# First full kernel for a four-layer residual GNN: ten gather, combine and scatter passes over the edges, with node-side matmuls and layer norms, on hand-placed semaphores

A Trainium2 kernel in raw Bass, reviewed for correctness before it was run.

## The reference

~~~python
import numpy as np
import jax
import jax.numpy as jnp
def _softmax(x, axis=-1):
    return jax.nn.softmax(x, axis=axis)
def _gelu(x):
    return jax.nn.gelu(x, approximate=True)
def _silu(x):
    return jax.nn.silu(x)
def _sigmoid(x):
    return jax.nn.sigmoid(x)
def _layernorm(x, axis=-1, eps=1e-05):
    m = jnp.mean(x, axis=axis, keepdims=True)
    v = jnp.var(x, axis=axis, keepdims=True)
    return (x - m) / jnp.sqrt(v + eps)
def _scatter_add(tgt, idx, src, axis=0):
    return tgt.at[idx].add(src)
def _segment_sum(src, seg, n):
    return jax.ops.segment_sum(src, seg, n)
kernel_name = 'mk_gnn_resnorm_d4_gnn_r16_6fe312'
def setup_inputs(seed: int=0):
    np.random.seed(seed)
    _w = jnp.asarray
    def _rec_inputs():
        import jax
        import jax.numpy as jnp
        _gk = jax.random.key(seed)
        x = -0.0003713 + 1 * jax.random.normal(jax.random.fold_in(_gk, 1), (6250, 128), jnp.float32)
        _s = jax.random.randint(jax.random.fold_in(_gk, 2), (50000,), 0, 6250, jnp.int32)
        _d = jax.random.randint(jax.random.fold_in(_gk, 3), (50000,), 0, 6250, jnp.int32)
        _loop = jnp.arange(6250, dtype=jnp.int32)
        src = jnp.concatenate([_s, _d, _loop])
        dst = jnp.concatenate([_d, _s, _loop])
        _o = jnp.argsort(dst, stable=True)
        src = src[_o]
        dst = dst[_o]
        edge_attr_64 = 0.000135552 + 1.00015 * jax.random.normal(jax.random.fold_in(_gk, 12), (106250, 64), jnp.float32)
        return (x, src, dst, edge_attr_64)
    x, src, dst, edge_attr_64 = _rec_inputs()
    def _L0_gnn_setup():
        import jax, jax.numpy as jnp
        import numpy as np
        EPS = 0.0
        key = jax.random.key(seed)
        k_x, k_e, k_w1, k_w2 = jax.random.split(key, 4)
        N, E, D = (6250, 625000, 128)
        x = jax.random.normal(k_x, (N, D), dtype=jnp.float32)
        edge_index = jax.random.randint(k_e, (2, E), 0, N, dtype=jnp.int32)
        s = 1.0 / np.sqrt(D)
        W1 = jax.random.normal(k_w1, (D, D), dtype=jnp.float32) * s
        b1 = jnp.zeros((D,), dtype=jnp.float32)
        W2 = jax.random.normal(k_w2, (D, D), dtype=jnp.float32) * s
        b2 = jnp.zeros((D,), dtype=jnp.float32)
        return {'x': x, 'edge_index': edge_index, 'W1': W1, 'b1': b1, 'W2': W2, 'b2': b2}
    _L0_gnn_all = _L0_gnn_setup()
    _L0_gnn_in = {k: v for k, v in _L0_gnn_all.items() if k in ('W1', 'b1', 'W2', 'b2')}
    del _L0_gnn_all
    def _L1_gnn_setup():
        import jax, jax.numpy as jnp
        import numpy as np
        N = 3125
        E = 50000
        F_IN = 128
        HID = 128
        OUT = 128
        def _lin_init(key, fan_in, fan_out):
            s = 1.0 / np.sqrt(fan_in)
            kw, kb = jax.random.split(key)
            W = jax.random.uniform(kw, (fan_in, fan_out), minval=-s, maxval=s, dtype=jnp.float32)
            b = jax.random.uniform(kb, (fan_out,), minval=-s, maxval=s, dtype=jnp.float32)
            return (W, b)
        key = jax.random.key(seed)
        kx, ke, k1, k2, k3, k4 = jax.random.split(key, 6)
        x = jax.random.normal(kx, (N, F_IN), dtype=jnp.float32)
        edge_index = jax.random.randint(ke, (2, E), 0, N, dtype=jnp.int32)
        W1, b1 = _lin_init(k1, F_IN, HID)
        W2, b2 = _lin_init(k2, HID, HID)
        W3, b3 = _lin_init(k3, HID, HID)
        W4, b4 = _lin_init(k4, HID, OUT)
        return {'x': x, 'edge_index': edge_index, 'W1': W1, 'b1': b1, 'W2': W2, 'b2': b2, 'W3': W3, 'b3': b3, 'W4': W4, 'b4': b4}
    _L1_gnn_all = _L1_gnn_setup()
    _L1_gnn_in = {k: v for k, v in _L1_gnn_all.items() if k in ('W1', 'b1', 'W2', 'b2', 'W3', 'b3', 'W4', 'b4')}
    del _L1_gnn_all
    def _L2_gnn_setup():
        import jax, jax.numpy as jnp
        import numpy as np
        N_NODES = 3125
        N_EDGES = 50000
        NODE_DIM = 128
        EDGE_DIM = 64
        key = jax.random.key(seed)
        ks = jax.random.split(key, 9)
        src = jax.random.randint(ks[0], (N_EDGES,), 0, N_NODES)
        dst = jax.random.randint(ks[1], (N_EDGES,), 0, N_NODES)
        nfeat = jax.random.normal(ks[2], (N_NODES, NODE_DIM), dtype=jnp.float32)
        efeat = jax.random.normal(ks[3], (N_EDGES, EDGE_DIM), dtype=jnp.float32)
        Wn = jax.random.normal(ks[4], (NODE_DIM, NODE_DIM), dtype=jnp.float32) * NODE_DIM ** (-0.5)
        bn = jax.random.normal(ks[5], (NODE_DIM,), dtype=jnp.float32) * 0.02
        We = jax.random.normal(ks[6], (EDGE_DIM, NODE_DIM), dtype=jnp.float32) * EDGE_DIM ** (-0.5)
        be = jax.random.normal(ks[7], (NODE_DIM,), dtype=jnp.float32) * 0.02
        resid = jax.random.normal(ks[8], (1, NODE_DIM), dtype=jnp.float32) * 0.02
        return {'src': src, 'dst': dst, 'nfeat': nfeat, 'efeat': efeat, 'Wn': Wn, 'bn': bn, 'We': We, 'be': be, 'resid': resid}
    _L2_gnn_all = _L2_gnn_setup()
    _L2_gnn_in = {k: v for k, v in _L2_gnn_all.items() if k in ('Wn', 'bn', 'We', 'be', 'resid')}
    del _L2_gnn_all
    def _L3_gnn_setup():
        import jax, jax.numpy as jnp
        import numpy as np
        N_NODES = 3125
        N_EDGES = 50000
        D_IN = 128
        D_HID = 128
        def _sage_conv(x, src, dst, W_l, b_l, W_r, num_nodes):
            msgs = x[src]
            agg = jax.ops.segment_sum(msgs, dst, num_segments=num_nodes)
            cnt = jax.ops.segment_sum(jnp.ones((dst.shape[0], 1), x.dtype), dst, num_segments=num_nodes)
            agg = agg / jnp.maximum(cnt, 1.0)
            return agg @ W_l.T + b_l + x @ W_r.T
        key = jax.random.key(seed)
        ks = jax.random.split(key, 8)
        x = jax.random.normal(ks[0], (N_NODES, D_IN), dtype=jnp.float32)
        edge_index = jax.random.randint(ks[1], (2, N_EDGES), 0, N_NODES, dtype=jnp.int64)
        s0 = 1.0 / np.sqrt(D_IN)
        s1 = 1.0 / np.sqrt(D_HID)
        return {'x': x, 'edge_index': edge_index, 'W_l0': jax.random.uniform(ks[2], (D_HID, D_IN), jnp.float32, -s0, s0), 'b_l0': jnp.zeros((D_HID,), jnp.float32), 'W_r0': jax.random.uniform(ks[3], (D_HID, D_IN), jnp.float32, -s0, s0), 'W_l1': jax.random.uniform(ks[4], (D_HID, D_HID), jnp.float32, -s1, s1), 'b_l1': jnp.zeros((D_HID,), jnp.float32), 'W_r1': jax.random.uniform(ks[5], (D_HID, D_HID), jnp.float32, -s1, s1)}
    _L3_gnn_all = _L3_gnn_setup()
    _L3_gnn_in = {k: v for k, v in _L3_gnn_all.items() if k in ('W_l0', 'b_l0', 'W_r0', 'W_l1', 'b_l1', 'W_r1')}
    del _L3_gnn_all
    return {'x': x, 'src': src, 'dst': dst, 'edge_attr_64': edge_attr_64, 'L0_gnn_W1': _L0_gnn_in['W1'], 'L0_gnn_b1': _L0_gnn_in['b1'], 'L0_gnn_W2': _L0_gnn_in['W2'], 'L0_gnn_b2': _L0_gnn_in['b2'], 'L1_gnn_W1': _L1_gnn_in['W1'], 'L1_gnn_b1': _L1_gnn_in['b1'], 'L1_gnn_W2': _L1_gnn_in['W2'], 'L1_gnn_b2': _L1_gnn_in['b2'], 'L1_gnn_W3': _L1_gnn_in['W3'], 'L1_gnn_b3': _L1_gnn_in['b3'], 'L1_gnn_W4': _L1_gnn_in['W4'], 'L1_gnn_b4': _L1_gnn_in['b4'], 'L2_gnn_Wn': _L2_gnn_in['Wn'], 'L2_gnn_bn': _L2_gnn_in['bn'], 'L2_gnn_We': _L2_gnn_in['We'], 'L2_gnn_be': _L2_gnn_in['be'], 'L2_gnn_resid': _L2_gnn_in['resid'], 'L3_gnn_W_l0': _L3_gnn_in['W_l0'], 'L3_gnn_b_l0': _L3_gnn_in['b_l0'], 'L3_gnn_W_r0': _L3_gnn_in['W_r0'], 'L3_gnn_W_l1': _L3_gnn_in['W_l1'], 'L3_gnn_b_l1': _L3_gnn_in['b_l1'], 'L3_gnn_W_r1': _L3_gnn_in['W_r1']}
def reference(x, src, dst, edge_attr_64, L0_gnn_W1, L0_gnn_b1, L0_gnn_W2, L0_gnn_b2, L1_gnn_W1, L1_gnn_b1, L1_gnn_W2, L1_gnn_b2, L1_gnn_W3, L1_gnn_b3, L1_gnn_W4, L1_gnn_b4, L2_gnn_Wn, L2_gnn_bn, L2_gnn_We, L2_gnn_be, L2_gnn_resid, L3_gnn_W_l0, L3_gnn_b_l0, L3_gnn_W_r0, L3_gnn_W_l1, L3_gnn_b_l1, L3_gnn_W_r1):
    import jax
    import jax.numpy as jnp
    def _L0_gnn_ref(x, edge_index, W1, b1, W2, b2):
        import jax, jax.numpy as jnp
        import numpy as np
        EPS = 0.0
        src = edge_index[0]
        dst = edge_index[1]
        agg = jax.ops.segment_sum(x[src], dst, num_segments=x.shape[0])
        h = (1.0 + EPS) * x + agg
        h = jax.nn.relu(h @ W1.T + b1)
        h = h @ W2.T + b2
        return jax.nn.relu(h)
    def _L1_gnn_ref(x, edge_index, W1, b1, W2, b2, W3, b3, W4, b4):
        import jax, jax.numpy as jnp
        import numpy as np
        N = 3125
        E = 50000
        F_IN = 128
        HID = 128
        OUT = 128
        def _lin_init(key, fan_in, fan_out):
            s = 1.0 / np.sqrt(fan_in)
            kw, kb = jax.random.split(key)
            W = jax.random.uniform(kw, (fan_in, fan_out), minval=-s, maxval=s, dtype=jnp.float32)
            b = jax.random.uniform(kb, (fan_out,), minval=-s, maxval=s, dtype=jnp.float32)
            return (W, b)
        n = x.shape[0]
        loop = jnp.arange(n, dtype=edge_index.dtype)
        src = jnp.concatenate([edge_index[0], loop])
        dst = jnp.concatenate([edge_index[1], loop])
        deg = jax.ops.segment_sum(jnp.ones(src.shape[0], dtype=x.dtype), dst, num_segments=n)
        dinv = jnp.where(deg > 0, jax.lax.rsqrt(deg), 0.0)
        norm = dinv[src] * dinv[dst]
        def gcn_conv(h, W, b):
            h = h @ W
            msg = h[src] * norm[:, None]
            agg = jax.ops.segment_sum(msg, dst, num_segments=n)
            return agg + b
        h = jax.nn.relu(gcn_conv(x, W1, b1))
        h = jax.nn.relu(gcn_conv(h, W2, b2))
        h = jax.nn.relu(gcn_conv(h, W3, b3))
        return gcn_conv(h, W4, b4)
    def _L2_gnn_ref(src, dst, nfeat, efeat, Wn, bn, We, be, resid):
        import jax, jax.numpy as jnp
        import numpy as np
        N_NODES = 3125
        N_EDGES = 50000
        NODE_DIM = 128
        EDGE_DIM = 64
        N = nfeat.shape[0]
        in_deg = jax.ops.segment_sum(jnp.ones(src.shape[0], dtype=nfeat.dtype), dst, num_segments=N)
        degs = in_deg + 1.0
        norm = degs ** (-0.5)
        edge_norm = (norm[src] * norm[dst])[:, None]
        h = nfeat @ Wn + bn
        e = efeat @ We + be
        msg = edge_norm * (h[src] + e)
        agg = jax.ops.segment_sum(msg, dst, num_segments=N)
        residual = (h + resid) / degs[:, None]
        return agg + residual
    def _L3_gnn_ref(x, edge_index, W_l0, b_l0, W_r0, W_l1, b_l1, W_r1):
        import jax, jax.numpy as jnp
        import numpy as np
        N_NODES = 3125
        N_EDGES = 50000
        D_IN = 128
        D_HID = 128
        def _sage_conv(x, src, dst, W_l, b_l, W_r, num_nodes):
            msgs = x[src]
            agg = jax.ops.segment_sum(msgs, dst, num_segments=num_nodes)
            cnt = jax.ops.segment_sum(jnp.ones((dst.shape[0], 1), x.dtype), dst, num_segments=num_nodes)
            agg = agg / jnp.maximum(cnt, 1.0)
            return agg @ W_l.T + b_l + x @ W_r.T
        src, dst = (edge_index[0], edge_index[1])
        n = x.shape[0]
        h = _sage_conv(x, src, dst, W_l0, b_l0, W_r0, n)
        h = jax.nn.relu(h)
        out = _sage_conv(h, src, dst, W_l1, b_l1, W_r1, n)
        return out
    edge_index = jnp.stack([src, dst])
    x = _layernorm(x + _L0_gnn_ref(x, edge_index, L0_gnn_W1, L0_gnn_b1, L0_gnn_W2, L0_gnn_b2), axis=-1)
    x = _layernorm(x + _L1_gnn_ref(x, edge_index, L1_gnn_W1, L1_gnn_b1, L1_gnn_W2, L1_gnn_b2, L1_gnn_W3, L1_gnn_b3, L1_gnn_W4, L1_gnn_b4), axis=-1)
    x = _layernorm(x + _L2_gnn_ref(src, dst, x, edge_attr_64, L2_gnn_Wn, L2_gnn_bn, L2_gnn_We, L2_gnn_be, L2_gnn_resid), axis=-1)
    x = _layernorm(x + _L3_gnn_ref(x, edge_index, L3_gnn_W_l0, L3_gnn_b_l0, L3_gnn_W_r0, L3_gnn_W_l1, L3_gnn_b_l1, L3_gnn_W_r1), axis=-1)
    return x
_drawn_inputs = setup_inputs
def setup_inputs(seed=0):
    import zlib
    import numpy as np
    out = dict(_drawn_inputs(seed))
    spreads = {'L0_gnn_b1': (0.0, 0.329),
     'L0_gnn_b2': (0.0, 0.1),
     'L3_gnn_b_l0': (0.0, 0.1),
     'L3_gnn_b_l1': (0.0, 0.1)}
    factors = {'L1_gnn_W1': 5.358,
     'L1_gnn_b1': 8.0,
     'L1_gnn_W2': 3.099,
     'L1_gnn_b2': 5.254,
     'L1_gnn_W3': 2.693,
     'L2_gnn_be': 3.104,
     'L2_gnn_resid': 56.09,
     'L1_gnn_b3': 3.206,
     'L2_gnn_bn': 3.001}
    for name, (base, spread) in spreads.items():
        noise = np.random.default_rng([zlib.crc32(name.encode()), seed]).standard_normal(out[name].shape)
        drawn = base * np.exp(spread * noise) if base else spread * noise
        out[name] = jnp.asarray(drawn.astype(out[name].dtype))
    for name, factor in factors.items():
        out[name] = (out[name] * factor).astype(out[name].dtype)
    return out
~~~

## The kernel

A first version; none has passed the check yet.

The kernel keeps node features in SBUF and two DRAM tables, `Hd` (rows to gather) and `Gd` (running sums). It runs ten edge passes of 833 tiles of 128 edges: one for degrees, one for edge attributes, eight for the layers. In each tile, equal destinations are merged by an equality-matrix matmul, and only the first occurrence is scattered back; later ones get an out-of-range index. Between passes the sums are transposed, multiplied by the weights in PSUM, normalised on VectorE and written out as the next table.

~~~python
import concourse.bass as bass
from concourse import mybir
from contextlib import ExitStack
P = 128
def build(nc, a, out):
    fp32 = mybir.dt.float32
    i32 = mybir.dt.int32
    ALU = mybir.AluOpType
    ACT = mybir.ActivationFunctionType
    AX = mybir.AxisListType.X
    ds = bass.ds
    N, D = a["x"].shape
    E, DE = a["edge_attr_64"].shape
    NB = -(-N // P)
    NP = NB * P
    NTAIL = N - (NB - 1) * P
    J = 17
    GE = P * J
    NG = -(-E // GE)
    PTAIL = (E - (NG - 1) * GE) // J
    assert PTAIL * J == E - (NG - 1) * GE
    NT = NG * J
    PADNODE = NP - 1
    QB = 7
    NQ = NB // QB
    QN = QB * P
    UN = QN // 2
    EPS = 1e-5
    FAR = 1.0e6
    Hd = nc.dram_tensor("h_rows", (NP, D), fp32).ap()
    Gd = nc.dram_tensor("sum_rows", (NP, D), fp32).ap()
    Ed = nc.dram_tensor("attr_rows", (NP, D), fp32).ap()
    dinv_d = nc.dram_tensor("dinv_vec", (NP,), fp32).ap()
    rc_d = nc.dram_tensor("rc_vec", (NP,), fp32).ap()
    PASSES = ["cnt", "attr"] + list(range(8))
    SELF = [0, 1, 2, 3, 4]
    with ExitStack() as ctx:
        def sb(name, shape, dt=fp32):
            return ctx.enter_context(nc.sbuf_tensor(name, shape, dt))
        def sem(name):
            return ctx.enter_context(nc.semaphore(name))
        XN = sb("XN", [P, NP])
        HN = sb("HN", [P, NP])
        HR = sb("HR", [P, NP])
        AGN = sb("AGN", [P, NP])
        AT = sb("AT", [P, NP])
        TB = sb("TB", [P, NP])
        RB = sb("RB", [P, NP])
        T1 = sb("T1", [P, QN])
        ST = sb("ST", [P, QB, 6])
        MV = sb("MV", [P, QB, 2])
        VE = sb("VE", [P, QB])
        SD = sb("SD", [P, QB])
        RS = sb("RS", [P, QB])
        srcI = sb("srcI", [P, NT], i32)
        dstI = sb("dstI", [P, NT], i32)
        dstF = sb("dstF", [P, NT])
        ident = sb("ident", [P, P])
        ones = sb("ones", [P, P])
        zeros = sb("zeros", [P, P])
        low = sb("low", [P, P])
        WR = sb("WR", [P, 6, P])
        WT = sb("WT", [P, 6, P])
        WN = sb("WN", [P, 5, P])
        We2 = sb("We2", [P, P])
        BC = sb("BC", [P, 4])
        BR = sb("BR", [P, 7, P])
        CN = sb("CN", [P, NB])
        dinv = sb("dinv", [P, NB])
        rc = sb("rc", [P, NB])
        idg = sb("idg", [P, NB])
        c1 = sb("c1", [P, NB])
        c2 = sb("c2", [P, NB])
        SQ = sb("SQ", [P, NB])
        si = sb("si", [P, 1], i32)
        di = sb("di", [P, 1], i32)
        xi = sb("xi", [P, 1], i32)
        Dg = sb("Dg", [P, P])
        M = sb("M", [P, P])
        ML = sb("ML", [P, P])
        cl = sb("cl", [P, 1])
        far = sb("far", [P, 1])
        msg = sb("msg", [P, P])
        old = sb("old", [P, P])
        new = sb("new", [P, P])
        at = sb("at", [P, P])
        PS = ctx.enter_context(nc.psum_tensor("PS", [P, 4096], fp32))
        X, Y, Z = PS[:, 0:1024], PS[:, 1024:2048], PS[:, 2048:3072]
        PB, PC = PS[:, 3072:3072 + P], PS[:, 3584:3584 + P]
        s_w = sem("weights_loaded")
        s_cst = sem("constants_ready")
        s_idx = sem("indices_loaded")
        s_pad = sem("pads_set")
        s_dst = sem("dst_float")
        s_wt = sem("weights_transposed")
        s_wc = sem("weights_copied")
        s_x = sem("x_loaded")
        s_tab = {p: sem(f"tables_{p}") for p in PASSES}
        s_stage = {p: sem(f"staged_{p}") for p in PASSES}
        s_g = {p: sem(f"gathered_{p}") for p in PASSES}
        s_old = {p: sem(f"old_{p}") for p in PASSES}
        s_bc = {p: sem(f"dst_row_{p}") for p in PASSES}
        s_m = {p: sem(f"match_{p}") for p in PASSES}
        s_cmb = {p: sem(f"combined_{p}") for p in PASSES}
        s_new = {p: sem(f"new_{p}") for p in PASSES}
        s_sc = {p: sem(f"scattered_{p}") for p in PASSES}
        s_attr = sem("attr_tile")
        s_held = sem("held")
        s_scrap = sem("scrap")
        s_cn = sem("cnt_loaded")
        s_sq = sem("cnt_plus_one")
        s_sr = sem("cnt_root")
        s_deg = sem("degree_factors")
        s_dv = sem("factors_stored")
        s_rb = sem("factor_row_loaded")
        s_agn = sem("sums_loaded")
        s_ax = sem("sums_transposed")
        s_axf = sem("sums_transposed_free")
        s_at = sem("AT_ready")
        s_ea = sem("EA_ready")
        s_xf, s_xfree = sem("X_full"), sem("X_free")
        s_yf, s_yfree = sem("Y_full"), sem("Y_free")
        s_zf, s_zfree = sem("Z_full"), sem("Z_free")
        s_tb = sem("TB_ready")
        s_var = sem("variance")
        s_sd = sem("deviation")
        s_xn = sem("XN_ready")
        s_h = sem("H_ready")
        s_out = sem("stored")
        XU = dict(zip(range(9), [0, 7, 14, 14, 14, 14, 14, 14, 14]))
        YU = {0: 0, 1: 7, 2: 14, 3: 21, 4: 28, 5: 42, 6: 49, 7: 56}
        ZU = {4: 0, 5: 7, 6: 14}
        TU = {0: 0, 1: 7, 2: 14, 3: 21, 4: 28, 5: 35, 6: 42}
        LU = {0: 0, 4: 7, 5: 14, 7: 21}
        def agu(p):
            return 7 * p + (7 if p >= 4 else 0)
        block = ctx.enter_context(nc.Block())
        def tiles(eng, body):
            with eng.Fori(0, NG - 1) as g:
                with eng.Fori(0, J) as j:
                    body(g, j, g * J + j, P)
            with eng.Fori(0, J) as j:
                body(NG - 1, j, (NG - 1) * J + j, PTAIL)
        def rows(t):
            return t.rearrange("(b p) f -> p b f", p=P)
        def blk(t):
            return t[:, :].rearrange("p (b f) -> p b f", f=P)
        @block.sync
        def _(sp):
            for k, w in enumerate(["L0_gnn_W1", "L0_gnn_W2", "L3_gnn_W_l0", "L3_gnn_W_r0", "L3_gnn_W_l1", "L3_gnn_W_r1"]):
                sp.dma_start(WR[:, k, :], a[w][:, :]).then_inc(s_w, 16)
            for k, w in enumerate(["L1_gnn_W1", "L1_gnn_W2", "L1_gnn_W3", "L1_gnn_W4", "L2_gnn_Wn"]):
                sp.dma_start(WN[:, k, :], a[w][:, :]).then_inc(s_w, 16)
            for k in range(2):
                sp.dma_start(We2[DE * k:DE * k + DE, :], a["L2_gnn_We"][:, :]).then_inc(s_w, 16)
            with nc.allow_non_contiguous_dma(reason="a bias of 128 words on partitions"):
                for k, b in enumerate(["L0_gnn_b1", "L1_gnn_b1", "L1_gnn_b2", "L1_gnn_b3"]):
                    sp.dma_start(BC[:, k:k + 1], a[b].rearrange("(p o) -> p o", o=1)).then_inc(s_w, 16)
            for k, b in enumerate(["L0_gnn_b2", "L1_gnn_b4", "L2_gnn_bn", "L2_gnn_be", "L3_gnn_b_l0", "L3_gnn_b_l1"]):
                sp.dma_start(BR[:, k, :], a[b].partition_broadcast(P)).then_inc(s_w, 16)
            sp.dma_start(BR[:, 6, :], a["L2_gnn_resid"][0, :].partition_broadcast(P)).then_inc(s_w, 16)
            sp.wait_ge(s_pad, 1)
            for t, name in ((srcI, "src"), (dstI, "dst")):
                v = t[:, :].rearrange("p (g j) -> p g j", j=J)
                sp.dma_start(v[:, 0:NG - 1, :], a[name][0:(NG - 1) * GE].rearrange("(g p j) -> p g j", p=P, j=J)).then_inc(s_idx, 16)
                sp.dma_start(v[0:PTAIL, NG - 1, :], a[name][(NG - 1) * GE:E].rearrange("(p j) -> p j", j=J)).then_inc(s_idx, 16)
            sp.dma_start(blk(XN)[:, 0:NB - 1, :], rows(a["x"][0:(NB - 1) * P, :])).then_inc(s_x, 16)
            sp.dma_start(blk(XN)[0:NTAIL, NB - 1, :], a["x"][(NB - 1) * P:N, :]).then_inc(s_x, 16)
            def tables(p, h, g0):
                sp.dma_start(rows(Hd), h).then_inc(s_tab[p], 16)
                sp.dma_start(rows(Gd), g0).then_inc(s_tab[p], 16)
            flat = [P, NB, P]
            zero = zeros[:, :].unsqueeze(1).to_broadcast(flat)
            sp.wait_ge(s_cst, 1)
            tables("cnt", ones[:, :].unsqueeze(1).to_broadcast(flat), zero)
            sp.wait_ge(s_sc["cnt"], 16 * NT)
            with nc.allow_non_contiguous_dma(reason="one word of each row"):
                sp.dma_start(CN[:, :], rows(Gd)[:, :, 0]).then_inc(s_cn, 16)
            sp.wait_ge(s_cn, 16)
            sp.wait_ge(s_deg, 2)
            with nc.allow_non_contiguous_dma(reason="a word of each node"):
                sp.dma_start(dinv_d.rearrange("(b p) -> p b", p=P), dinv[:, :]).then_inc(s_dv, 16)
                sp.dma_start(rc_d.rearrange("(b p) -> p b", p=P), rc[:, :]).then_inc(s_dv, 16)
            sp.wait_ge(s_dv, 32)
            sp.dma_start(RB[:, :], dinv_d.partition_broadcast(P)).then_inc(s_rb, 16)
            def attr_tile(g, j, t, n):
                sp.wait_ge(s_held, t + 1)
                if n == P:
                    sp.dma_start(at[0:n, 0:DE], a["edge_attr_64"][ds(g * GE, GE), :].rearrange("(p j) f -> p j f", j=J)[:, ds(j, 1), :]).then_inc(s_attr, 16)
                else:
                    sp.dma_start(at[0:n, 0:DE], a["edge_attr_64"][g * GE:E, :].rearrange("(p j) f -> p j f", j=J)[:, ds(j, 1), :]).then_inc(s_attr, 16)
            tables("attr", blk(HN), zero)
            tiles(sp, attr_tile)
            sp.wait_ge(s_sc["attr"], 16 * NT)
            sp.dma_start(Ed[:, :], Gd[:, :]).then_inc(s_dv, 16)
            sp.wait_ge(s_dv, 48)
            sp.wait_ge(s_x, 32)
            for p in range(8):
                if p:
                    sp.wait_ge(s_h, 7 * p)
                h = blk(XN if p in (0, 6) else HN)
                tables(p, h, h if p in SELF else zero)
                sp.wait_ge(s_sc[p], 16 * NT)
                if p == 4:
                    sp.dma_start(blk(AGN), rows(Ed)).then_inc(s_agn, 16)
                    sp.wait_ge(s_ax, agu(4))
                sp.dma_start(blk(AGN), rows(Gd)).then_inc(s_agn, 16)
                sp.wait_ge(s_agn, 16 * (p + 1 + (p >= 4)))
                if p == 5:
                    sp.wait_ge(s_yf, YU[5] + 7)
                    sp.dma_start(RB[:, :], rc_d.partition_broadcast(P)).then_inc(s_rb, 16)
            sp.wait_ge(s_h, 7 * 8)
            sp.dma_start(rows(out[0:(NB - 1) * P, :]), blk(XN)[:, 0:NB - 1, :]).then_inc(s_out, 16)
            sp.dma_start(out[(NB - 1) * P:N, :], blk(XN)[0:NTAIL, NB - 1, :]).then_inc(s_out, 16)
            sp.wait_ge(s_out, 32)
        @block.gpsimd
        def _(pool):
            nc.gpsimd.memset(srcI[:, (NG - 1) * J:], 0)
            nc.gpsimd.memset(XN[:, (NB - 1) * P:], 0.0)
            nc.gpsimd.memset(dstI[:, (NG - 1) * J:], PADNODE).then_inc(s_pad, 1)
            nc.gpsimd.memset(zeros[:, :], 0.0)
            nc.gpsimd.memset(at[:, :], 0.0)
            nc.gpsimd.memset(ones[:, :], 1.0)
            pool.drain()
            nc.gpsimd.affine_select(out=ident[:, :], in_=ones[:, :], compare_op=ALU.is_equal, fill=0.0, base=0,
                                    pattern=[[1, P]], channel_multiplier=-1)
            nc.gpsimd.affine_select(out=low[:, :], in_=ones[:, :], compare_op=ALU.is_gt, fill=0.0, base=0,
                                    pattern=[[-1, P]], channel_multiplier=1).then_inc(s_cst, 1)
            for p in PASSES:
                pool.wait_ge(s_tab[p], 32)
                def tile(g, j, t, n):
                    pool.wait_ge(s_stage[p], t + 1)
                    pool.sem_inc(s_scrap, 1)
                    nc.gpsimd.indirect_dma_start(out=msg[:, :], out_offset=None, in_=Hd[:, :],
                                                 in_offset=bass.IndirectOffsetOnAxis(ap=si[:, 0:1], axis=0)).then_inc(s_g[p], 16)
                    nc.gpsimd.indirect_dma_start(out=old[:, :], out_offset=None, in_=Gd[:, :],
                                                 in_offset=bass.IndirectOffsetOnAxis(ap=di[:, 0:1], axis=0)).then_inc(s_old[p], 16)
                    pool.wait_ge(s_new[p], t + 1)
                    pool.sem_inc(s_scrap, 1)
                    nc.gpsimd.indirect_dma_start(out=Gd[:, :], out_offset=bass.IndirectOffsetOnAxis(ap=xi[:, 0:1], axis=0),
                                                 in_=new[:, :], in_offset=None, bounds_check=NP - 1,
                                                 oob_is_err=False).then_inc(s_sc[p], 16)
                tiles(pool, tile)
        @block.vector
        def _(dve):
            v = nc.vector
            dve.wait_ge(s_idx, 64)
            v.tensor_copy(dstF[:, :], dstI[:, :]).then_inc(s_dst, 1)
            dve.wait_ge(s_cst, 1)
            dve.wait_ge(s_w, 16 * 24)
            dve.wait_ge(s_wt, 1)
            v.tensor_copy(WT[:, :, :].rearrange("p k f -> p (k f)"), X[:, 0:6 * P]).then_inc(s_wc, 1)
            dve.drain()
            def spread(p):
                def tile(g, j, t, n):
                    v.tensor_copy(si[:, :], srcI[:, ds(t, 1)])
                    v.tensor_copy(di[:, :], dstI[:, ds(t, 1)])
                    v.tensor_scalar(Dg[:, :], ident[:, :], dstF[:, ds(t, 1)], None, ALU.mult).then_inc(s_stage[p], 1)
                    dve.wait_ge(s_bc[p], t + 1)
                    v.tensor_scalar(M[:, :], PB, dstF[:, ds(t, 1)], None, ALU.is_equal)
                    dve.drain()
                    v.tensor_tensor_reduce(out=ML[:, :], in0=M[:, :], in1=low[:, :], scale=1.0, scalar=0.0,
                                           op0=ALU.mult, op1=ALU.add, accum_out=cl[:, :])
                    dve.drain()
                    v.tensor_scalar(far[:, :], cl[:, :], 0.5, FAR, ALU.is_gt, ALU.mult)
                    dve.drain()
                    dve.wait_ge(s_g[p], 16 * (t + 1))
                    if p == "attr":
                        v.tensor_tensor(xi[:, :], far[:, :], dstF[:, ds(t, 1)], ALU.add)
                        dve.wait_ge(s_attr, 16 * (t + 1))
                        v.tensor_tensor(msg[:, :], msg[:, :], at[:, :], ALU.mult).then_inc(s_m[p], 1)
                        dve.drain().then_inc(s_held, 1)
                    else:
                        v.tensor_tensor(xi[:, :], far[:, :], dstF[:, ds(t, 1)], ALU.add).then_inc(s_m[p], 1)
                    dve.wait_ge(s_cmb[p], t + 1)
                    dve.sem_inc(s_scrap, 1)
                    dve.wait_ge(s_old[p], 16 * (t + 1))
                    v.tensor_tensor(new[:, :], PC, old[:, :], ALU.add).then_inc(s_new[p], 1)
                    dve.wait_ge(s_sc[p], 16 * (t + 1))
                    dve.sem_inc(s_scrap, 1)
                tiles(dve, tile)
            spread("cnt")
            dve.wait_ge(s_cn, 16)
            v.tensor_scalar(c1[:, :], CN[:, :], 1.0, None, ALU.add).then_inc(s_sq, 1)
            v.tensor_scalar(c2[:, :], CN[:, :], 1.0, None, ALU.max)
            dve.wait_ge(s_sr, 1)
            v.reciprocal(dinv[:, :], SQ[:, :])
            dve.drain()
            v.reciprocal(idg[:, :], c1[:, :])
            v.reciprocal(rc[:, :], c2[:, :]).then_inc(s_deg, 1)
            v.tensor_copy(blk(HN), dinv[:, :].unsqueeze(2).to_broadcast([P, NB, P])).then_inc(s_deg, 1)
            dve.drain().then_inc(s_held, 1)
            dve.drain()
            spread("attr")
            def three(ap):
                return ap.rearrange("p (b f) -> p b f", f=P)
            def row(k):
                return BR[:, k, :].unsqueeze(1).to_broadcast([P, QB, P])
            def of(t, q):
                return t[:, ds(q * QB, QB)].unsqueeze(2).to_broadcast([P, QB, P])
            def norm(p, q):
                for b in range(QB):
                    v.bn_stats(ST[:, b, :], T1[:, b * P:(b + 1) * P])
                dve.drain()
                for b in range(QB):
                    v.bn_aggr(MV[:, b, :], ST[:, b, :])
                dve.drain()
                v.tensor_scalar(VE[:, :], MV[:, :, 1], EPS, None, ALU.add).then_inc(s_var, 1)
                dve.wait_ge(s_sd, LU[p] + q + 1)
                v.reciprocal(RS[:, :], SD[:, :])
                dve.drain()
                for b in range(QB):
                    last = v.tensor_scalar(XN[:, ds(q * QN + b * P, P)], T1[:, b * P:(b + 1) * P], MV[:, b, 0:1], RS[:, b:b + 1],
                                           ALU.subtract, ALU.mult)
                return last
            def y_full(n):
                dve.drain()
                dve.wait_ge(s_yf, n)
            for p in range(8):
                spread(p)
                if p in (1, 2, 3, 6, 7):
                    dve.wait_ge(s_rb, 16 if p < 4 else 32)
                with dve.Fori(0, NQ) as q:
                    dve.wait_ge(s_ax, agu(p) + q + 1)
                    cols = ds(q * QN, QN)
                    if p in (1, 2, 3, 6, 7):
                        v.tensor_tensor(AT[:, cols], X[:, 0:QN], RB[:, cols], ALU.mult).then_inc(s_at, 1)
                    else:
                        v.tensor_copy(AT[:, cols], X[:, 0:QN]).then_inc(s_at, 1)
                    dve.drain().then_inc(s_axf, 1)
                with dve.Fori(0, NQ) as q:
                    cols = ds(q * QN, QN)
                    y_full(YU[p] + q + 1)
                    y = three(Y[:, 0:QN])
                    t1 = three(T1[:, :])
                    if p == 0:
                        v.tensor_tensor(t1, y, row(0), ALU.add).then_inc(s_yfree, 1)
                        dve.drain()
                        v.scalar_tensor_tensor(out=T1[:, :], in0=T1[:, :], scalar=0.0, in1=XN[:, cols], op0=ALU.max, op1=ALU.add)
                        dve.drain()
                        norm(p, q)
                        dve.drain()
                        v.tensor_tensor(three(HN[:, cols]), three(XN[:, cols]), of(dinv, q), ALU.mult).then_inc(s_h, 1)
                    elif p in (1, 2, 3):
                        v.tensor_tensor(three(HN[:, cols]), y, of(dinv, q), ALU.mult).then_inc(s_h, 1)
                        dve.drain().then_inc(s_yfree, 1)
                    elif p == 4:
                        v.tensor_tensor(t1, y, of(dinv, q), ALU.mult).then_inc(s_yfree, 1)
                        dve.drain()
                        v.tensor_tensor(t1, t1, row(1), ALU.add)
                        dve.drain()
                        v.tensor_tensor(T1[:, :], T1[:, :], XN[:, cols], ALU.add)
                        dve.drain()
                        norm(p, q).then_inc(s_xn, 1)
                    elif p == 5:
                        v.tensor_tensor(t1, y, of(dinv, q), ALU.mult).then_inc(s_yfree, 1)
                        dve.drain()
                        v.tensor_tensor(T1[:, :], T1[:, :], XN[:, cols], ALU.add)
                        dve.drain()
                        v.tensor_tensor(T1[:, :], T1[:, :], HR[:, cols], ALU.add)
                        dve.drain()
                        norm(p, q).then_inc(s_xn, 1)
                        dve.drain().then_inc(s_h, 1)
                    elif p == 6:
                        v.tensor_tensor(t1, y, row(4), ALU.add).then_inc(s_yfree, 1)
                        dve.drain()
                        v.tensor_scalar(HN[:, cols], T1[:, :], 0.0, None, ALU.max).then_inc(s_h, 1)
                    else:
                        v.tensor_tensor(t1, y, row(5), ALU.add).then_inc(s_yfree, 1)
                        dve.drain()
                        v.tensor_tensor(T1[:, :], T1[:, :], XN[:, cols], ALU.add)
                        dve.drain()
                        norm(p, q).then_inc(s_h, 1)
                if p == 4:
                    with dve.Fori(0, NQ) as q:
                        cols = ds(q * QN, QN)
                        y_full(YU[4] + 7 + q + 1)
                        v.tensor_tensor(three(T1[:, :]), three(Y[:, 0:QN]), row(2), ALU.add).then_inc(s_yfree, 1)
                        dve.drain()
                        v.tensor_tensor(three(HN[:, cols]), three(T1[:, :]), row(3), ALU.add)
                        v.tensor_tensor(three(HR[:, cols]), three(T1[:, :]), row(6), ALU.add)
                        dve.drain()
                        v.tensor_tensor(three(HR[:, cols]), three(HR[:, cols]), of(idg, q), ALU.mult)
                        v.tensor_tensor(three(HN[:, cols]), three(HN[:, cols]), of(dinv, q), ALU.mult).then_inc(s_h, 1)
        @block.scalar
        def _(act):
            s = nc.scalar
            act.wait_ge(s_sq, 1)
            s.activation(SQ[:, :], c1[:, :], ACT.Sqrt).then_inc(s_sr, 1)
            def root(n):
                act.wait_ge(s_var, n)
                s.activation(SD[:, :], VE[:, :], ACT.Sqrt).then_inc(s_sd, 1)
            for p in range(8):
                if p == 4:
                    with act.Fori(0, NQ) as q:
                        act.wait_ge(s_ax, agu(4) - 7 + q + 1)
                        s.copy(RB[:, ds(q * QN, QN)], X[:, 0:QN]).then_inc(s_ea, 1)
                        act.drain().then_inc(s_axf, 1)
                if p in (0, 1):
                    with act.Fori(0, NQ) as q:
                        act.wait_ge(s_xf, XU[p] + q + 1)
                        for h in range(2):
                            last = s.activation(TB[:, ds(q * QN + h * UN, UN)], X[:, 512 * h:512 * h + UN], ACT.Relu,
                                                bias=BC[:, p:p + 1])
                        last.then_inc(s_tb, 1)
                        act.drain().then_inc(s_xfree, 1)
                        if p == 0:
                            root(LU[p] + q + 1)
                elif p in (2, 3):
                    with act.Fori(0, NQ) as q:
                        act.wait_ge(s_at, 7 * p + q + 1)
                        cols = ds(q * QN, QN)
                        s.activation(TB[:, cols], AT[:, cols], ACT.Relu, bias=BC[:, p:p + 1]).then_inc(s_tb, 1)
                elif p in (4, 5, 6):
                    with act.Fori(0, NQ) as q:
                        if p < 6:
                            root(LU[p] + q + 1)
                        act.wait_ge(s_zf, ZU[p] + q + 1)
                        s.copy(TB[:, ds(q * QN, QN)], Z[:, 0:QN]).then_inc(s_tb, 1)
                        act.drain().then_inc(s_zfree, 1)
                else:
                    with act.Fori(0, NQ) as q:
                        root(LU[p] + q + 1)
        @block.tensor
        def _(pe):
            t_ = nc.tensor
            pe.wait_ge(s_cst, 1)
            pe.wait_ge(s_w, 16 * 24)
            for k in range(6):
                last = t_.transpose(X[:, k * P:(k + 1) * P], WR[:, k, :], ident[:, :])
            last.then_inc(s_wt, 1)
            pe.wait_ge(s_wc, 1)
            pe.sem_inc(s_xfree, 1)
            pe.sem_inc(s_yfree, 1)
            pe.sem_inc(s_zfree, 1)
            pe.sem_inc(s_axf, 1)
            def spread(p):
                def tile(g, j, t, n):
                    pe.wait_ge(s_stage[p], t + 1)
                    t_.matmul(PB, ones[:, :], Dg[:, :], start=True, stop=True).then_inc(s_bc[p], 1)
                    pe.wait_ge(s_m[p], t + 1)
                    t_.matmul(PC, M[:, :], msg[:, :], start=True, stop=True).then_inc(s_cmb[p], 1)
                tiles(pe, tile)
            def sums(n, loaded):
                pe.wait_ge(s_agn, 16 * loaded)
                for q in range(NQ):
                    pe.wait_ge(s_axf, n + q + 1)
                    for b in range(QB):
                        last = t_.transpose(X[:, b * P:(b + 1) * P], AGN[:, ds(q * QN + b * P, P)], ident[:, :])
                    last.then_inc(s_ax, 1)
            def node_stage(n, q, parts):
                pe.wait_ge(s_yfree, n + q + 1)
                for b in range(QB):
                    for k, (t, w, rows_) in enumerate(parts):
                        last = t_.matmul(Y[:, b * P:(b + 1) * P], t[0:rows_, ds(q * QN + b * P, P)], w,
                                         start=k == 0, stop=k == len(parts) - 1)
                last.then_inc(s_yf, 1)
            def turn(p, q, source):
                pe.wait_ge(s_zfree, ZU[p] + q + 1)
                for b in range(QB):
                    last = t_.transpose(Z[:, b * P:(b + 1) * P], source[:, ds(q * QN + b * P, P)], ident[:, :])
                last.then_inc(s_zf, 1)
            for p in PASSES:
                spread(p)
                if p in ("cnt", "attr"):
                    continue
                if p == 4:
                    sums(agu(4) - 7, 5)
                sums(agu(p), p + 1 + (p >= 4))
                pe.wait_ge(s_at, 7 * (p + 1))
                if p in (0, 1):
                    w = WT[:, 0, :] if p == 0 else WN[:, 0, :]
                    for q in range(NQ):
                        pe.wait_ge(s_xfree, XU[p] + q + 1)
                        for h in range(2):
                            last = t_.matmul(X[:, 512 * h:512 * h + UN], w, AT[:, ds(q * QN + h * UN, UN)], start=True, stop=True)
                        last.then_inc(s_xf, 1)
                        pe.wait_ge(s_tb, TU[p] + q + 1)
                        node_stage(YU[p], q, [(TB, WT[:, 1, :] if p == 0 else WN[:, 1, :], P)])
                elif p in (2, 3):
                    for q in range(NQ):
                        pe.wait_ge(s_tb, TU[p] + q + 1)
                        node_stage(YU[p], q, [(TB, WN[:, p, :], P)])
                elif p == 4:
                    for q in range(NQ):
                        node_stage(YU[p], q, [(AT, ident[:, :], P)])
                        pe.wait_ge(s_xn, q + 1)
                        turn(p, q, XN)
                    for q in range(NQ):
                        pe.wait_ge(s_tb, TU[p] + q + 1)
                        node_stage(YU[p] + 7, q, [(TB, WN[:, 4, :], P)])
                elif p == 5:
                    pe.wait_ge(s_ea, 7)
                    for q in range(NQ):
                        node_stage(YU[p], q, [(AT, ident[:, :], P), (RB, We2[:, :], P)])
                        pe.wait_ge(s_xn, 7 + q + 1)
                        turn(p, q, XN)
                elif p == 6:
                    pe.wait_ge(s_tb, TU[6])
                    for q in range(NQ):
                        node_stage(YU[p], q, [(AT, WT[:, 2, :], P), (TB, WT[:, 3, :], P)])
                        pe.wait_ge(s_h, 7 * 6 + q + 1)
                        turn(p, q, HN)
                else:
                    pe.wait_ge(s_tb, TU[6] + 7)
                    for q in range(NQ):
                        node_stage(YU[p], q, [(AT, WT[:, 4, :], P), (TB, WT[:, 5, :], P)])
_INS = ['x', 'src', 'dst', 'edge_attr_64', 'L0_gnn_W1', 'L0_gnn_b1', 'L0_gnn_W2', 'L0_gnn_b2', 'L1_gnn_W1', 'L1_gnn_b1',
        'L1_gnn_W2', 'L1_gnn_b2', 'L1_gnn_W3', 'L1_gnn_b3', 'L1_gnn_W4', 'L1_gnn_b4', 'L2_gnn_Wn', 'L2_gnn_bn',
        'L2_gnn_We', 'L2_gnn_be', 'L2_gnn_resid', 'L3_gnn_W_l0', 'L3_gnn_b_l0', 'L3_gnn_W_r0', 'L3_gnn_W_l1',
        'L3_gnn_b_l1', 'L3_gnn_W_r1']
def kernel(**inputs):
    import numpy as _np
    import concourse.bacc as _bacc
    from concourse import mybir as _mybir
    from concourse.bass_utils import run_bass_kernel_spmd as _run
    nc = _bacc.Bacc("TRN2", target_bir_lowering=False, num_devices=1)
    arrays, aps = {}, {}
    for name in _INS:
        v = _np.ascontiguousarray(inputs[name])
        arrays[f"in_{name}_dram"] = v
        aps[name] = nc.dram_tensor(f"in_{name}_dram", v.shape, _mybir.dt.from_np(v.dtype), kind="ExternalInput").ap()
    out = nc.dram_tensor("out_0_dram", inputs["x"].shape, _mybir.dt.float32, kind="ExternalOutput").ap()
    build(nc, aps, out)
    r = _run(nc, [arrays], core_ids=[0])
    return r.results[0]["out_0_dram"]
~~~

## The check

The check is the build for the chip, then a run in the instruction-level simulator with its race detector on. The run must end, and the outputs must be finite and agree with the reference within bounds. The ways it can end:

A. it passes
B. a data race: two accesses to the same memory (SBUF, PSUM or DRAM) that nothing orders, a PSUM bank conflict among them
C. a semaphore race: a wait that different increments can meet, or an increment or clear that is not ordered with a wait and can change what the wait sees
D. deadlock or hang: instructions wait on each other for ever, whether the build finds the cycle, the simulator stops, or the run times out
E. NaN or inf turns up in an output or on the way
F. wrong values: finite, but they differ from the reference by more than the check allows
G. a read of memory that was never written or still holds another tile's data, or an access out of bounds
H. the build refuses the kernel: no space, an operand or instruction that the hardware rules do not allow, or a check of the builder such as low-precision accumulation
I. the chip stops the program with an error

## The review, before the run

**Edge tile.**
- `si`, `di`, `Dg` are written before `then_inc(s_stage[p], 1)`. Pool and PE wait for `t + 1`.
- VectorE waits on `s_bc`, `s_g`, `s_cmb`, `s_old` and finally `s_sc[p], 16 * (t + 1)` before the next tile. So `si`, `di`, `xi`, `msg`, `old`, `new`, `M` and `Dg` are never rewritten in flight.
- The next gather of `Gd` follows the previous scatter's full count. Each semaphore has one DMA in flight, or the wait is for the total.
- VectorE read-after-write pairs (`M`, `cl`, `far`) have a `drain()` between them.
- `at` is guarded by `s_held`: one increment before the pass, one per tile, against waits of `t + 1`.

**Duplicates.** `low` is strictly lower, so `cl` counts earlier equal destinations. `FAR` makes the index at least 1,000,000, above `bounds_check=NP - 1` = 6271. No in-range index repeats within a scatter.

**Padding.** 106250 = 48·2176 + 106·17. Tail lanes use source 0 and node 6271. `XN`'s last block is zeroed before its load (`s_pad`). `at[:, 64:]` stays zero, so the second copy of `We` in `We2` adds nothing. Pad rows stay finite.

**Counts.**
- `s_ax` reaches 28 after passes 0–3 and 42 after pass 4, which matches `agu`.
- `s_axf` starts at 1. ScalarE's seven pass-4 increments lie between VectorE's, ordered through PE's wait for 36.
- `s_yf` reaches 28, 42, 49, 56, 63, as `YU` expects. `s_yfree` is the same plus one credit.
- `s_tb` is 42 at pass 6 and 49 at pass 7. `s_var`/`s_sd` follow `LU`. `s_h` ends at 56. `s_agn` is 80 and 96 in pass 4 and 112 in pass 5.
- No cycle found: in pass 0 ScalarE raises `s_tb` before waiting in `root`.

**Reused buffers.**
- `RB` holds dinv, then transposed attribute sums, then reciprocal counts. ScalarE's write follows pass 3 through `s_ax`. PE waits on `s_ea`. The last load waits for `s_yf` 49.
- `TB` in pass 6 is read by `node_stage` before `turn` lets ScalarE replace the same columns.
- In pass 4 `AGN` is reloaded only after `s_ax` 35.
- ScalarE reads `BC` without its own `s_w` wait, but PE's wait and `s_xf` order it.

**PSUM.** X, Y and Z take two banks each; PB and PC take banks 6 and 7. Every matmul output lies inside one bank. Two-part sums run back to back, so a start flag (which, per the Trainium skill's "PSUM — Partial Sum Buffer", clears written-bits over the whole bank) never cuts an open group.

**Mathematics.** Self loops enter through `SELF`. `dinv` serves layers 1 and 2 alike, `be` is folded into `HN`, and the residual is divided by degree. Weight orientations agree with the reference. Node ids are at most 6271, exact in fp32 through `PB`.

**Space.** Tensors take about 209,344 bytes per partition, against roughly 208 KiB (212,992) usable in the Trainium skill's "SBUF — State Buffer". It fits, with under 4 KiB spare.

**Doubtful.**
- The attribute DMA pairs `at[0:n, 0:DE]` (two dimensions) with `[:, ds(j, 1), :]` (three). A strict shape check would refuse it. This place deserves the least trust.
- There are 34 + 9·10 = 124 semaphores of 256, before reserved ones.
- `s_scrap` climbs to 33,320, though nothing waits on it.
- 8330 serial tiles with three indirect DMAs each make a long simulation.
- `tensor_tensor_reduce` and register-valued waits rely on builder support.

No missing order and no wrong count was found. What remains is build limits and run time.

Chances: A 46%, B 9%, C 4%, D 12%, E 2%, F 5%, G 3%, H 18%, I 1%.

Forecast: A.

## The result

The version passed the check.

## Why

The run decides only that every place held together. No earlier try and no run with a part left out is shown, so the reasons below come from reading the code, and every slip named is not run.

**The edge tile.** PE reads `msg` but never waits on `s_g`. The order goes through VectorE. It does `dve.wait_ge(s_g[p], 16 * (t + 1))` before the instruction that raises `s_m`, and PE waits for `s_m` before `t_.matmul(PC, M[:, :], msg[:, :], ...)`. Moving that wait below the `s_m` increment would let PE read `msg` while the gather writes it.

At the tile's end, `dve.wait_ge(s_sc[p], 16 * (t + 1))` holds back the next `s_stage`. So the next gather of `Gd` cannot overtake the scatter. Without it a destination shared by two successive tiles could lose a sum.

**Duplicates.** `M` has equal columns for equal destinations, so all their lanes hold the same combined total. `low` with `ALU.is_gt` finds earlier equals, and `FAR` pushes later lanes past `bounds_check=NP - 1`. Each row is therefore named at most once per scatter. With a non-strict compare every lane would count itself, and nothing would be stored.

**X under two credits.** Banks 0 and 1 serve the sum transposes (`s_axf`) and the first matmul of passes 0 and 1 (`s_xfree`). Neither credit knows of the other.
- Going in, `pe.wait_ge(s_at, 7 * (p + 1))` shows that VectorE has read all seven transposed groups.
- Coming out, `pe.wait_ge(s_tb, TU[p] + q + 1)` at `q` = 6 shows that ScalarE has read the last matmul.

Without the `s_at` wait in pass 0, the first matmul would need only `s_xfree` at 1. The initial credit already gives that, so it could overwrite sums not yet copied.

**X's halves.** Each is placed at `512 * h` with a width of 448. At offset `UN` the second would run from 448 to 896 and cross a bank boundary.

**Counts.** In pass 4 `s_axf` enters at 1 + 28 = 29, and the attribute sums wait for 29 to 35. ScalarE brings it to 36, which the node sums need first. `s_yf` stands at 42 after pass 4's two loops, as `YU[5]` says, and the reload of `RB` waits for 49. Had `YU[5]` been 35, that reload would have waited only for 42 and could have replaced attribute sums still to be multiplied.

**Layer algebra.** `dinv` is made from the count plus one, and `SELF` adds the node's own row in passes 0 to 4. Pass 5 starts from zero, since the residual carries the node there. Adding 5 to `SELF` would give finite, wrong values.

**Build.** The attribute DMA, with a two-dimensional target and a three-dimensional source, was accepted. So were the 209,344 bytes per partition, the 124 semaphores, and waits on register values.

Not settled: the numerical margin, which waits are redundant, and whether the detector would object to two lanes storing one row.

## On a chip

The skill's "VectorE: DVE Perf Modes" warns that dense completion increments from several engines can deadlock on trn2, and this code has VectorE, TensorE, GpSimd (by `sem_inc`) and the DMAs incrementing in each of 8330 tiles; no chip run is shown. The ScalarE page gives `Sqrt` a loose error budget, so the layer norms need a measured comparison. Nothing shown settles whether a scatter with lanes beyond `bounds_check` still gives its full 16 on the chip.

## The review in hindsight

The forecast was right. What decided it was following shared objects to a wait that really covers them: "VectorE waits on `s_bc`, `s_g`, `s_cmb`, `s_old` and finally `s_sc[p], 16 * (t + 1)` before the next tile", and then matching offset tables such as `agu`, `YU` and `LU` to their increments. With those closed, build limits and run time were left, and the review said so.

There are two real gaps. It checked the counts of `s_axf` but never asked how X passes between that credit and `s_xfree`, although both guard the same banks. The waits on `s_at` and `s_tb` answer this, and the review does not quote them for it. It also says almost nothing of rounding: `Sqrt`, and sums rounded again at every tile.

The largest share outside A, 18% for H, rested mainly on the shapes of `at[0:n, 0:DE]` and its source. The review rightly called that dependent on the builder's strictness, which the code alone does not tell. The build accepted it.

## What to carry to other kernels

When one PSUM region serves two producer and consumer pairs with separate credits, look for the wait that hands it from one pair to the other; correct counts within each pair do not show it. Where a consumer of DMA data has no wait of its own, follow the chain through the other engine and check that the DMA wait stands before the increment the consumer waits for. Give each indirect scatter unique destination rows and combine duplicates first, because repeated rows in one DMA are not summed.
